# A change to a kernel

A Trainium2 kernel in raw Bass. Each change is traced through the code before it is run; then its result is given, and at the end why.

## The inputs

The reference program's inputs, by name, type and shape:

~~~text
x: float32 [4, 256, 128]
ctx_1024: float32 [4, 256, 128]
fside_1xSxS2_0: float32 [1, 256, 256]
fside_SxS2_0: float32 [256, 256]
mask_Bx1xSxS2_ik1: int32 [4, 1, 256, 256]
mask_BxS2_bk0: bool [4, 256]
g_xattn: float32 [4]
g_ffn: float32 [4]
L0_xattn_adj: float32 [256, 256]
L0_xattn_Wq: float32 [128, 128]
L0_xattn_bq: float32 [128]
L0_xattn_Wk: float32 [128, 128]
L0_xattn_bk: float32 [128]
L0_xattn_Wv: float32 [128, 128]
L0_xattn_bv: float32 [128]
L0_xattn_Wo: float32 [128, 128]
L0_xattn_bo: float32 [128]
L0_ffn_weight: float32 [128, 128]
L0_ffn_bias: float32 [128]
L1_xattn_in_proj_w: float32 [384, 128]
L1_xattn_in_proj_b: float32 [384]
L1_xattn_out_proj_w: float32 [128, 128]
L1_xattn_out_proj_b: float32 [128]
L1_ffn_w_r1: float32 [128, 32]
L1_ffn_b_r1: float32 [32]
L1_ffn_w_r2: float32 [32, 8]
L1_ffn_b_r2: float32 [8]
L1_ffn_w_h1: float32 [128, 32]
L1_ffn_b_h1: float32 [32]
L1_ffn_w_h2: float32 [32, 1]
L1_ffn_b_h2: float32 [1]
L1_ffn_expert_w1: float32 [8, 256, 64]
L1_ffn_expert_b1: float32 [8, 64]
L1_ffn_expert_w2: float32 [8, 64, 384]
L1_ffn_expert_b2: float32 [8, 384]
L1_ffn_w_s1: float32 [256, 64]
L1_ffn_b_s1: float32 [64]
L1_ffn_w_s2: float32 [64, 384]
L1_ffn_b_s2: float32 [384]
L1_ffn_shared_weight: float32 []
L1_ffn_w_f1: float32 [128, 256]
L1_ffn_b_f1: float32 [256]
L1_ffn_w_f2: float32 [256, 128]
L1_ffn_b_f2: float32 [128]
L1_ffn_integration_weight: float32 [128]
L1_ffn_mu: float32 [128]
L2_xattn_Wq: float32 [128, 128]
L2_xattn_bq: float32 [128]
L2_xattn_Wk: float32 [128, 128]
L2_xattn_bk: float32 [128]
L2_xattn_Wv: float32 [128, 128]
L2_xattn_bv: float32 [128]
L2_xattn_Wo: float32 [128, 128]
L2_xattn_bo: float32 [128]
L2_ffn_w_gate: int32 [384, 128]
L2_ffn_w_up: int32 [384, 128]
L2_ffn_w_down: int32 [128, 384]
L3_xattn_Wq: float32 [128, 512]
L3_xattn_Wkv: float32 [128, 1024]
L3_xattn_Wout: float32 [512, 128]
L3_xattn_gm: float32 [128]
L3_xattn_bm: float32 [128]
L3_xattn_gl: float32 [128]
L3_xattn_bl: float32 [128]
L3_ffn_w_gate: float32 [128, 8]
L3_ffn_c_fc: float32 [8, 128, 384]
L3_ffn_c_proj: float32 [8, 192, 128]
~~~

## The kernel

This version passes the check below. Parts that the changes do not touch are left out, as marked.

~~~python
from contextlib import ExitStack
import concourse.bass as bass
from concourse import mybir
P = 128
B, S, D = 4, 256, 128
TOK = B * S
NT = TOK // P
TPB = S // P
NC = TOK // 512
H16, DH = 16, 8
PAD = 32
HG = P // PAD
# ... lines 13 to 15 left out
NE = 8
HID1 = 64
HID2 = 384
FF3 = 384
FA = FF3 // 2
F2 = FA - P
# ... lines 22 to 37 left out
def columns():
    at, table = 0, {}
# ... lines 40 to 76 left out
COL, NCOL = columns()
EDGES = [0, COL["wk1"][0], COL["wr1"][0], COL["wq3"][0], COL["wg"][0], NCOL]
# ... lines 79 to 106 left out
def program(nc, x_in, ctx_in, ctxT_in, w_in, adj_in, mask_in, pad_in, wint_in, out):
    with ExitStack() as stack:
        def sb(name, shape, dt=F32):
            return stack.enter_context(nc.sbuf_tensor(name, shape, dt))
        def sem(name):
            return stack.enter_context(nc.semaphore(name))
        bank = [stack.enter_context(nc.psum_tensor(f"bank{i}", [P, 512], F32)) for i in range(8)]
        W = sb("W", [P, NCOL])
        X = sb("X", [P, NT, D])
        XN = sb("XN", [P, NT, D])
        XT = sb("XT", [P, TOK])
        CT = sb("CT", [P, TOK])
# ... lines 119 to 123 left out
        ARENA = sb("ARENA", [P, 20480])
        RING = sb("RING", [P, 14, 512])
        small = sb("small", [P, 848])
        NMX = sb("NMX", [P, 2 * UNITS])
        SUMS = sb("SUMS", [P, 2 * UNITS])
        def w(name, a=0, b=None, rows=P, row0=0):
            at, width = COL[name]
            return W[row0:row0 + rows, at + a:at + (width if b is None else b)]
        def col(name, i=0, rows=P):
            at = COL["cols"][0] + CI[name][0] + i
            return W[0:rows, at:at + 1]
        ident = w("ident")
        MASK = ARENA[:, 12288:14336].bitcast(I32).rearrange("p (b q k) -> p b q k", b=B, q=TPB)
        ROWS = w("expert_row").bitcast(BF16)
        GATE = small[:, 0:8]
        BQS = small[:, 8:11]
        BKQ = small[:, 576:600].rearrange("p (g i) -> p g i", g=4)
        WARM = small[:, 600:601]
        MINUS = small[:, 608:616]
        NANQ, NANB = small[:, 20:28], small[:, 28:32]
        STAT = small[:, 32:80].rearrange("p (t s) -> p t s", t=NT)
        MV = small[:, 80:96].rearrange("p (t s) -> p t s", t=NT)
        RSTD = small[:, 96:104]
        VE = small[:, 104:112]
        HALF = small[:, 112:120]
        AMAX = small[:, 120:122]
        AMAXR = small[:, 122:124]
        SCL = small[:, 124:126]
        UNS = small[:, 128:129]
        SWC = small[:, 130:131]
        SWI = small[:, 131:132]
        LOG = small[:, 140:204].rearrange("p (t e) -> p t e", t=NT)
        EXPL = small[:, 204:268].rearrange("p (t e) -> p t e", t=NT)
        SEL = small[:, 268:332].rearrange("p (t e) -> p t e", t=NT)
        SELB = small[:, 332:396].rearrange("p (t e) -> p t e", t=NT)
        WT8 = small[:, 396:460].rearrange("p (t e) -> p t e", t=NT)
        DEN = small[:, 468:476]
        RDEN = small[:, 476:484]
        RDEN3 = RDEN.rearrange("p (t o) -> p t o", o=1)
        NML = small[:, 484:492].rearrange("p (t o) -> p t o", o=1)
        IDXF = small[:, 492:508].rearrange("p (t k) -> p t k", t=NT)
        IWH = small[:, 536:537]
        BH2H = small[:, 535:536]
        QS = ARENA[:, 0:8192].bitcast(BF16).rearrange("p (h t) -> p h t", h=H16)
        KS = ARENA[:, 8192:12288].bitcast(BF16).rearrange("p (j t) -> p j t", j=H16 // 2)
        V = ARENA[:, 14336:14336 + NT * VW].rearrange("p (t f) -> p t f", t=NT)
        KFS = [ARENA[:, 15616:15616 + REST], ARENA[:, 15616:15616 + REST], ARENA[:, 12288:12288 + REST]]
        QF = ARENA[:, 16384:16384 + REST]
        KP = ARENA[:, 17152:18304].bitcast(BF16).rearrange("p (w t) -> p w t", w=3)
        QP = ARENA[:, 18304:19456].bitcast(BF16).rearrange("p (w t) -> p w t", w=3)
        Q32 = ARENA[:, 0:8192].rearrange("p (h t) -> p h t", h=H16)
        K32 = ARENA[:, 8192:12288].rearrange("p (j t) -> p j t", j=H16 // 2)
        BOR = small[3 * PAD:P, 720:848]
        ONE_AT = 3 * PAD + DH
        QT3 = ARENA[:, 0:4096].rearrange("p (g t) -> p g t", g=4)
        KT3 = ARENA[:, 4096:12288].rearrange("p (g b k) -> p g b k", g=4, b=B)
        V3 = ARENA[:, 12288:20480].rearrange("p (b t f) -> p b t f", b=B, t=4)
        OTR = XT[:, 0:2 * S].rearrange("p (s q) -> p s q", s=2)
        OTN = XN[:, :, :].rearrange("p t d -> p (t d)").rearrange("p (g q) -> p g q", g=4)
        OTNL = ARENA[:, 18304:19328].rearrange("p (g q) -> p g q", g=4)
        CX = RING[:, 8:10, :].rearrange("p a (t d) -> p (a t) d", d=D)
        XQ = ARENA[:, 19456:19968].bitcast(BF16)
        W8Q = ARENA[:, 19968:20032].bitcast(BF16)
        HIDR = ARENA[:, 0:5120].rearrange("p (e t) -> p e t", e=5)
        NERR = ARENA[:, 8576:9600]
        VEL = ARENA[:, 9600:10624]
        GACC = ARENA[:, 10624:11648]
        BACC = ARENA[:, 11648:12672]
        INT1 = ARENA[:, 12672:13696]
        SLOTS = ([RING[:, i, :] for i in range(12)] + [ARENA[:, 13696 + 512 * i:14208 + 512 * i] for i in range(13)]
                 + [ARENA[:, 5120 + 512 * i:5632 + 512 * i] for i in range(6)])
        RH = ARENA[:, 11648:12672]
        WROW = RING[:, 12, :].bitcast(BF16)
        WBF = small[:, 540:572].bitcast(BF16).rearrange("p (t e) -> p t e", t=NT)
        BE2H = small[:, 508:535]
        XNF = XN[:, :, :].rearrange("p t d -> p (t d)")
# ... lines 200 to 211 stand in the diff
            return SLOTS[SP_SLOTS + UN.index(e)]
        def AT_OF(e):
            return SLOTS[SP_SLOTS + 9 + UN.index(e)]
        def SBANK(n):
            return bank[(0, 1, 7)[n % 3]]
        def TBANK(n):
            return bank[(2, 3, 5)[n % 3]]
        def S_OF(n):
            return RING[:, n % 3, :].rearrange("p (q k) -> p q k", q=2)
        def P_OF(n):
            return RING[:, 3 + n % 4, :]
        def PT_OF(n):
            return RING[:, 7 + n % PT_SLOTS, :]
        def LP_OF(u):
            return RING[:, u % 6, :]
        LPT = RING[:, 6:14, :].rearrange("p a b -> p (a b)").rearrange("p (r h k q) -> p r h k q", r=2, h=2, k=4)
# ... lines 228 to 231 left out
        TMP8 = RING[:, 12, 0:64].rearrange("p (t e) -> p t e", t=NT)
        REST8 = RING[:, 12, 64:128].rearrange("p (t e) -> p t e", t=NT)
        FAR8 = RING[:, 12, 128:192].rearrange("p (t e) -> p t e", t=NT)
        MX2 = small[:, 460:468].rearrange("p (t o) -> p t o", o=1)
        s_ld = [sem(f"s_ld{i}") for i in range(len(EDGES) - 1)]
# ... lines 237 to 243 left out
        s_pool = sem("s_pool")
# ... lines 245 to 249 left out
        s_fa, s_ea = sem("s_fa"), sem("s_ea")
        s_fb, s_eb = sem("s_fb"), sem("s_eb")
        s_fd, s_ed = sem("s_fd"), sem("s_ed")
        s_adjm = sem("s_adjm")
        s_fk, s_ek = sem("s_fk"), sem("s_ek")
# ... lines 255 to 285 left out
        s_tt = {p: sem(f"s_tt{p}") for p in (2, 3)}
        s_t1 = [sem(f"s_t1{p}") for p in range(4)]
        s_t2 = [sem(f"s_t2{p}") for p in range(4)]
        s_p1 = [sem(f"s_p1{p}") for p in range(4)]
        s_p2 = [sem(f"s_p2{p}") for p in range(4)]
        s_a1 = [sem(f"s_a1{p}") for p in range(4)]
        s_a2 = [sem(f"s_a2{p}") for p in range(4)]
        s_pad = sem("s_pad")
        s_nerr = sem("s_nerr")
        s_xnext = sem("s_xnext")
# ... lines 296 to 301 stand in the diff
        s_pj = sem("s_pj")
        s_acc = sem("s_acc")
        s_ot = [sem(f"s_ot{c}") for c in range(NC)]
        s_back = sem("s_back")
        l_s, l_max, l_exp = sem("l_s"), sem("l_max"), sem("l_exp")
        l_t, l_te, l_to = sem("l_t"), sem("l_te"), sem("l_to")
        l_rs, l_pv, l_nm, l_on = sem("l_rs"), sem("l_pv"), sem("l_nm"), sem("l_on")
        l_o, l_x = sem("l_o"), sem("l_x")
        scratch = [nc.dram_tensor(f"scratch{i}", (H16 * 6 * DH, TOK), BF16, kind="Internal").ap() for i in range(6)]
        wrows = nc.dram_tensor("wrows", (NE * NT, P), F32, kind="Internal").ap()
        block = stack.enter_context(nc.Block())
        class Ring:
            def __init__(self, banks, full, empty, full0=0, empty0=0):
                self.banks, self.full, self.empty, self.n = banks, full, empty, 0
                self.full0, self.empty0 = full0, empty0
            def fill(self, eng):
                k = len(self.banks)
                if self.n >= k:
                    eng.wait_ge(self.empty, self.empty0 + self.n - k + 1)
                self.n += 1
                return bank[self.banks[(self.n - 1) % k]]
            def take(self, eng):
                self.n += 1
                eng.wait_ge(self.full, self.full0 + self.n)
                return bank[self.banks[(self.n - 1) % len(self.banks)]]
        def rings():
            return (Ring((6, 7), s_fa, s_ea), Ring((4, 5), s_fb, s_eb),
                    Ring((2, 3), s_fk, s_ek), Ring((0, 1), s_fd, s_ed), Ring((6, 4), s_hf, s_he))
        class Mixed:
            def __init__(self, banks, full):
                self.banks, self.full, self.freed, self.n = banks, full, [], 0
            def fill(self, eng, emptied, value):
                k = len(self.banks)
                if len(self.freed) >= k:
                    eng.wait_ge(*self.freed[-k])
                self.freed.append((emptied, value))
                return bank[self.banks[(len(self.freed) - 1) % k]]
            def drain(self, eng, banks):
                k = len(self.banks)
                for i in range(len(self.freed) - k, len(self.freed)):
                    if self.banks[i % k] in banks:
                        eng.wait_ge(*self.freed[i])
            def take(self, eng):
                self.n += 1
                eng.wait_ge(self.full, self.n)
                return bank[self.banks[(self.n - 1) % len(self.banks)]]
# ... lines 348 to 364 left out
        def loop_rings(ra, rb):
            return Ring((6,), s_fa, s_ea, ra.n, ra.n), Ring((4,), s_fb, s_eb, rb.n, rb.n)
        def half(c):
            return slice(c * 512, (c + 1) * 512)
        @block.sync
        def _(sp):
            sp.dma_start(CT[:, :], ctxT_in).then_inc(s_ldc, 16)
            sp.dma_start(W[:, 0:EDGES[1]], w_in[:, 0:EDGES[1]]).then_inc(s_ld[0], 16)
# ... lines 373 to 377 left out
            def write(side, parts, slots, t0, t1, ready, n_ready, written):
                rows = scratch[side].rearrange("(h i d) t -> i h d t", h=H16, i=6)
                for part in range(3):
                    sp.wait_ge(ready, n_ready + part + 1)
                    for i in slots[part]:
                        sp.dma_start(rows[i][:, :, t0:t1], parts[:, part, t0 - S:t1 - S]).then_inc(written, 16)
            def read(side, dst, t0, t1, written, n_written, done):
                sp.wait_ge(written, n_written)
                rows = scratch[side].rearrange("(j e r) t -> e r j t", e=2, r=6 * DH)
                for e in range(2):
                    sp.dma_start(dst(e)[:, :, t0:t1], rows[e][:, :, t0:t1]).then_inc(done, 16)
# ... lines 389 to 402 left out
            for i in range(1, 5):
                sp.dma_start(W[:, EDGES[i]:EDGES[i + 1]], w_in[:, EDGES[i]:EDGES[i + 1]]).then_inc(s_ld[i], 16)
# ... lines 405 to 413 left out
            sp.wait_ge(s_fa, PV_AT[2] + UNITS // 4)
            sp.dma_start(CX, ctx_in).then_inc(s_ldcx, 16)
            sp.wait_ge(s_wcol, 1)
            sp.dma_start(wrows, WT3T).then_inc(s_wdram, 16)
            sp.wait_ge(s_wdram, 16)
            by_expert = wrows.rearrange("(e t) j -> e (t j)", e=NE)
            for e in range(NE):
                sp.dma_start(WROW3[:, e, :], by_expert[e:e + 1, :].to_broadcast([P, TOK])).then_inc(s_wrow[e], 16)
# ... lines 422 to 426 left out
        def _(pool):
            n_link, n_ln = [0], [0]
            def link(ins):
                n_link[0] += 1
                ins.then_inc(s_pool, 1)
                pool.wait_ge(s_pool, n_link[0])
# ... lines 433 to 478 left out
            def key_parts(a, first=True, second=True):
                pool.wait_ge(s_ek, (6, 10, 12)[a])
# ... lines 481 to 530 left out
            pool.wait_ge(s_ea, XT_AT[2])
# ... lines 532 to 535 left out
            def add1(p, e):
                h, k = half(p % NC), ADDS1[p].index(e)
# ... lines 538 to 546 left out
            def add2(p, e):
                h, k = half(p % NC), ADDS2[p].index(e)
# ... lines 549 to 605 left out
            add1(3, 7)
            add2(3, 6)
            pool.wait_ge(s_int, 2 * NC)
            roots()
            clear_pads()
            query_parts(2)
            reciprocals(2, EARLY_G, LG)
            pool.wait_ge(s_ldw, 16)
            pool.wait_ge(s_s, 3 * UNITS)
            nc.gpsimd.tensor_scalar(WINF, WINT[:, :, :], 1.0 / 127.0, None, ALU.mult).then_inc(s_win, 1)
            root(0, FAST)
# ... lines 617 to 622 stand in the diff
        def _(act):
            ra, rb, rk, rd, rh = rings()
            def empty_xt(cuts=[(0, 512), (512, 1024)]):
                for a, b in cuts:
                    nc.scalar.activation(XT[:, a:b], ra.take(act)[:, 0:b - a], ACT.Copy).then_inc(s_ea, 1)
            def keys(a):
                for t0, t1 in KEY_CUTS:
                    nc.scalar.activation(KFS[a][:, t0 - S:t1 - S], rk.take(act)[:, 0:t1 - t0], ACT.Identity,
                                         bias=col(f"bk{a}")).then_inc(s_ek, 1)
            def first_keys(a, g0, g1):
                for g in range(g0, g1):
                    nc.scalar.activation(K32[:, 2 * g:2 * g + 2, 0:P],
                                         rk.take(act)[:, 0:S].rearrange("p (k c) -> p k c", k=2), ACT.Identity,
                                         bias=BKQ[:, g, a:a + 1]).then_inc(s_ek, 1)
            def first_queries(a, g0, g1, ring, done):
                for g in range(g0, g1):
                    nc.scalar.activation(Q32[:, 2 * g:2 * g + 2, 0:P],
                                         ring.take(act)[:, 0:S].rearrange("p (k c) -> p k c", k=2), ACT.Identity,
                                         bias=BKQ[:, g, 3 + a:4 + a], scale=float(DH) ** -0.5).then_inc(done, 1)
            def later_xt():
                for t0, t1 in LATER:
                    nc.scalar.activation(XT[:, t0:t1], rh.take(act)[:, 0:t1 - t0], ACT.Copy).then_inc(s_he, 1)
# ... lines 645 to 648 left out
            def values(c0, c1, ring, done):
                for c in range(c0, c1):
                    nc.scalar.activation(V[:, 4 * c:4 * c + 4, 0:D],
                                         ring.take(act)[:, :].rearrange("p (t f) -> p t f", t=4),
                                         ACT.Copy).then_inc(done, 1)
            def out_row(ring, done):
                nc.scalar.activation(BOR, ring.take(act)[3 * PAD:P, 0:D], ACT.Copy).then_inc(done, 1)
            def last_xt(c):
                nc.scalar.activation(XT[:, half(c)], rk.take(act)[:, :], ACT.Copy).then_inc(s_ek, 1)
            def latents():
                for G in range(LG + 2):
                    if G < LG:
                        for j in range(4):
# ... lines 662 to 665 left out
                            nc.scalar.activation(LP_OF(u), bank[j][:, :], ACT.Exp, bias=NMX[:, u:u + 1],
                                                 accum_out=SUMS[:, u:u + 1]).then_inc(l_exp, 1)
                    if G >= 2:
# ... lines 669 to 672 left out
                        nc.scalar.activation(OTN3[:, H % 4, :], bank[7][:, 0:S], ACT.Copy).then_inc(l_on, 1)
                    if 1 <= G < LG + 1:
# ... lines 675 to 677 left out
                        for j in (1, 3):
                            u = 4 * E + j
                            act.wait_ge(l_t, u + 1)
                            nc.scalar.activation(LPT_OF(E, j % 2)[:, :, j // 2 * P:j // 2 * P + P],
                                                 bank[4 + u % 3][:, :].rearrange("p (k q) -> p k q", k=4),
                                                 ACT.Copy).then_inc(l_te, 1)
            def attention(a):
                three = a == 3
                base = UNITS * a
                if not three:
# ... lines 688 to 691 left out
                    if a == 1:
                        values(0, NC, ra, s_ea)
                    empty_xt([(0, S)])
                    first_queries(a, 0, 2, rk, s_ek)
                    later_xt()
                else:
                    for c in range(NC):
                        nc.scalar.activation(CT[:, half(c)], ra.take(act)[:, :], ACT.Identity,
                                             bias=col("bm"), scale=col("gm")).then_inc(s_ea, 1)
                    for m in range(8):
                        g, c = m // 2, m % 2
                        nc.scalar.activation(KT3[:, g, 2 * c:2 * c + 2, 0:S],
                                             ra.take(act)[:, :].rearrange("p (b k) -> p b k", b=2),
                                             ACT.Copy).then_inc(s_ea, 1)
                    for t in range(NT):
                        nc.scalar.activation(V3[:, t // 2, t % 2, :], ra.take(act)[:, :],
                                             ACT.Copy).then_inc(s_ea, 1)
                    for c in range(NC):
                        nc.scalar.activation(XT[:, half(c)], ra.take(act)[:, :], ACT.Identity,
                                             bias=col("bl"), scale=col("gl")).then_inc(s_ea, 1)
                    for m in range(8):
                        g, c = m // 2, m % 2
                        nc.scalar.activation(KT3[:, g, 2 * c:2 * c + 2, S:2 * S],
                                             ra.take(act)[:, :].rearrange("p (b k) -> p b k", b=2),
                                             ACT.Copy).then_inc(s_ea, 1)
                    for t in range(NT):
                        nc.scalar.activation(V3[:, t // 2, 2 + t % 2, :], ra.take(act)[:, :],
                                             ACT.Copy).then_inc(s_ea, 1)
                    for m in range(8):
                        g, c = m // 2, m % 2
                        nc.scalar.activation(QT3[:, g, half(c)], ra.take(act)[:, :], ACT.Copy,
                                             scale=float(DH8) ** 0.5).then_inc(s_ea, 1)
# ... lines 724 to 728 left out
                for t in range(UNITS + OTR_T):
# ... lines 730 to 748 left out
                    if 0 <= u < UNITS and u % 4 == 2:
                        n = base + u
                        act.wait_ge(s_t, n + 1)
                        if u >= PT_SLOTS:
                            act.wait_ge(s_fa, PV_AT[a] + (u - PT_SLOTS) // 4 + 1)
                        nc.scalar.activation(PT_OF(n), TBANK(n)[:, :], ACT.Copy).then_inc(s_te, 1)
                    if t >= OTR_T and (t - OTR_T) % 4 == 0 and (t - OTR_T) // 4 < UNITS // 4:
# ... lines 756 to 760 left out
                        nc.scalar.activation(OTR[:, G % 2, :], src[:, 0:S], ACT.Copy).then_inc(s_ea, 1)
                ra.n += la.n
            act.wait_ge(s_ld[0], 16)
# ... lines 764 to 771 left out
            act.wait_ge(s_ld[2], 16)
            act.wait_ge(s_kw, 96 * 3)
            empty_xt()
            for c in range(NC):
                nc.scalar.activation(RH[0:32, half(c)], ra.take(act)[0:32, :], ACT.Gelu,
                                     bias=col("br1", rows=32)).then_inc(s_ea, 1)
# ... lines 778 to 780 left out
            def hidden(p, js):
                h = half(p % NC)
                for j in js:
                    rows = P if j < 4 else HID1
                    nc.scalar.activation(HIDR[0:rows, j, h], r6.take(act)[0:rows, :], ACT.Gelu,
                                         bias=col("be1", j, rows=rows)).then_inc(s_h[p], 1)
# ... lines 787 to 807 left out
            def refine(p):
                h = half(p % NC)
                for j, (name, i, rows) in enumerate((("bh1", 0, 32), ("bf1", 0, P), ("bf1", 1, P))):
                    nc.scalar.activation(HIDR[0:rows, j, h], r6.take(act)[0:rows, :], ACT.Gelu,
                                         bias=col(name, i, rows=rows)).then_inc(s_rf[p], 1)
# ... lines 813 to 884 left out
            for c in range(NC):
                for h in range(3):
                    nc.scalar.activation(SG[:, h, half(c)], ra.take(act)[:, :], ACT.Silu).then_inc(s_ea, 1)
# ... lines 888 to 891 left out
            for k in range(3 * NE):
                if k == 3 * 3:
                    act.wait_ge(s_fb, ROWS_AT + 1)
                    nc.scalar.activation(WT3T, bank[(4, 5)[ROWS_AT % 2]][0:NE * NT, 0:P], ACT.Copy).then_inc(s_wcol, 1)
                src = ra.take(act)
                if k >= 4:
                    act.wait_ge(s_ed, HU_AT + k - 3)
                nc.scalar.activation(RING[:, k % 4, :], src[:, :], ACT.Silu).then_inc(s_ea, 1)
            act.wait_ge(s_acc, 1)
            nc.scalar.activation(OUTT[:, half(0)], bank[2][:, :], ACT.Copy).then_inc(s_ot[0], 1)
        @block.tensor
        def _(pe):
            ra, rb, rk, rd, rh = rings()
            n_xn = [0]
            def product(ring, terms, sem_full, cols=None):
                bk = ring.fill(pe)
                for i, (lhsT, rhs) in enumerate(terms):
                    m = lhsT.shape[-1]
                    mm = nc.tensor.matmul(bk[0:m, 0:rhs.shape[-1]], lhsT, rhs, start=(i == 0),
                                          stop=(i == len(terms) - 1))
                mm.then_inc(sem_full, 1)
            def turn(src, t0=0, t1=NT, ring=ra, full=s_fa):
                for t in range(t0, t1):
                    if (t - t0) % 4 == 0:
                        bk = ring.fill(pe)
                    pe.wait_ge(s_xn, NT * n_xn[0] + t + 1)
                    i = (t - t0) % 4
                    mm = nc.tensor.transpose(bk[:, i * P:(i + 1) * P], src[:, t, :], ident)
                    if i == 3 or t == t1 - 1:
                        mm.then_inc(full, 1)
                if t1 == NT:
                    n_xn[0] += 1
            def rehearse(n, bk=bank[0]):
                for _ in range(n):
                    nc.tensor.matmul(bk[:, 0:3 * P], ident, W[:, 0:3 * P], start=True, stop=True)
            def biases():
                at = COL["cols"][0] + CI["bk0"][0]
# ... lines 929 to 942 left out
            def first_keys(a, g0, g1):
                for g in range(g0, g1):
                    heads(rk.fill(pe)[:, 0:S], f"wk{a}", g, CT[:, 0:S]).then_inc(s_fk, 1)
            def first_queries(a, g0, g1, ring, full):
                for g in range(g0, g1):
                    heads(ring.fill(pe)[:, 0:S], f"wq{a}", g, XT[:, 0:S]).then_inc(full, 1)
# ... lines 949 to 952 left out
            def values(a, c0, c1, ring, full):
                for c in range(c0, c1):
# ... lines 955 to 959 left out
                    mm.then_inc(full, 1)
            def out_row(a, ring, full):
# ... lines 962 to 965 left out
                nc.tensor.matmul(o, w("ones", 0, PAD, rows=1), w(f"bo{a}", rows=1), start=False,
                                 stop=True).then_inc(full, 1)
# ... lines 968 to 1017 left out
            def attention(a):
                three = a == 3
                base = UNITS * a
                if not three:
# ... lines 1022 to 1029 left out
                    pe.wait_ge(s_ea, ra.n)
                    first_queries(a, 0, 2, rk, s_fk)
                else:
                    for part in range(2):
                        src = CT if part == 0 else XT
                        turn(CX if part == 0 else XN)
                        pe.wait_ge(s_ea, ra.n)
# ... lines 1037 to 1044 left out
                pe.wait_ge(s_ea, ra.n)
                if rd.n:
                    pe.wait_ge(s_ed, rd.n)
                pe.wait_ge(s_eb, rb.n)
# ... lines 1049 to 1053 left out
                for t in range(UNITS + SEL_T):
# ... lines 1055 to 1058 left out
                    if t < UNITS and b == 0 and t % 2 == 0:
                        if j == 0 and g < 2:
                            pe.wait_ge(s_ek, rk.n - 1 + g)
# ... lines 1062 to 1101 left out
                    if 0 <= u < UNITS:
                        n = base + u
                        if u == 0:
                            pe.wait_ge(s_ek, rk.n)
# ... lines 1106 to 1119 left out
                    if t >= OUT_T and (t - OUT_T) % 16 < TPB and (t - OUT_T) // 16 < B - 1:
                        q = (t - OUT_T) % 16
                        if q == 0:
                            pe.wait_ge(s_eb, rb.n + lb.n)
# ... lines 1124 to 1129 left out
                        if q == TPB - 1:
                            mm.then_inc(s_fb, 1)
                    k = t - PV_T
                    if k >= 0 and k % 4 <= 1 and k // 4 < UNITS // 4:
# ... lines 1134 to 1149 left out
                        if part == 1:
                            mm.then_inc(s_fa, 1)
                            otr_at[G] = ra.n + la.n
                    for G in range(UNITS // 4):
# ... lines 1154 to 1159 left out
                        else:
                            bk = lb.fill(pe)
                            pe.wait_ge(s_ea, otr_at[G])
# ... lines 1163 to 1172 left out
                        mm.then_inc(s_fb, 1)
                    if t == UNITS + PV_T - 2:
                        pe.wait_ge(s_eb, rb.n + lb.n - 1)
# ... lines 1176 to 1180 left out
                        pe.wait_ge(s_eb, rb.n + lb.n)
# ... lines 1182 to 1184 left out
                        mm.then_inc(s_fb, 1)
# ... lines 1186 to 1188 left out
                pe.wait_ge(s_ea, ra.n)
                pe.wait_ge(s_eb, rb.n)
                pe.wait_ge(s_max, 2 * (base + UNITS))
            pe.wait_ge(s_ld[0], 16)
# ... lines 1193 to 1195 left out
            pe.wait_ge(s_ld[1], 16)
# ... lines 1197 to 1203 left out
            for c in range(NC):
# ... lines 1205 to 1210 left out
                mm.then_inc(s_fb, 1)
            attention(1)
            pe.wait_ge(s_ld[2], 16)
# ... lines 1214 to 1216 left out
            at = ra.n
            for c in range(NC):
                pe.wait_ge(s_ea, at - 1 + c)
                product(ra, [(w("wr1"), XT[:, half(c)])], s_fa)
            r6, rw = six_banks(), weight_ring()
            def router():
                pe.wait_ge(s_ea, ra.n)
# ... lines 1224 to 1228 left out
                mm.then_inc(s_fb, 1)
            def weight_rows():
                pe.wait_ge(s_wt, 1)
                for c in range(NC):
                    bk = rb.fill(pe)
                    for i in range(4):
                        mm = nc.tensor.transpose(bk[0:3 * NE, i * P:(i + 1) * P], XN[:, 4 * c + i, 0:3 * NE], ident)
                    mm.then_inc(s_fb, 1)
            def weights(p, es):
                for e in es:
                    bk = rw.fill(pe, s_t1[p] if p < NC else s_tt[p], nth(e))
                    nc.tensor.matmul(bk[:, :], ROWS[0:3 * NE, e * P:(e + 1) * P], WROW[0:3 * NE, half(p % NC)],
                                     start=True, stop=True).then_inc(s_fw, 1)
# ... lines 1242 to 1253 left out
            def control(p, part, es, emptied):
                for e in es:
# ... lines 1256 to 1259 left out
                    nc.tensor.matmul(bk[:, :], w("we2", f, f + D, rows=HID1, row0=r),
                                     HIDR[r:r + HID1, j, half(p % NC)], start=True, stop=True).then_inc(s_f6, 1)
# ... lines 1262 to 1274 left out
            def halting(p):
# ... lines 1276 to 1278 left out
                nc.tensor.matmul(bk[:, :], w("wh2", rows=32), HIDR[0:32, 0, h], start=True, stop=True).then_inc(s_f6, 1)
# ... lines 1280 to 1293 left out
            pe.wait_ge(s_eb, rb.n)
# ... lines 1295 to 1315 left out
            weights(1, (6, 7))
            gates(1, (6, 7))
            hidden(2, (0, 1, 2, 3, 4))
            weights(2, (0, 1))
# ... lines 1320 to 1325 left out
            weights(2, (2, 3))
# ... lines 1327 to 1330 left out
            weights(2, (4, 5))
            betas(2, (2, 3, 4, 5))
            weights(2, (6, 7))
# ... lines 1334 to 1341 left out
            weights(3, (0, 1))
            gates(3, (2, 3))
            betas(2, (6, 7))
            weights(3, (2, 3))
# ... lines 1346 to 1350 left out
            weights(3, (4, 5))
# ... lines 1352 to 1354 left out
            weights(3, (6, 7))
# ... lines 1356 to 1360 left out
            for c in range(NC):
                if c == 1:
                    r6.drain(pe, (0, 2, 3, 6, 7))
                    first_keys(2, 0, 2)
                    values(2, 0, 1, ra, s_fa)
                pe.wait_ge(s_int, NC + c + 1)
                bk = rb.fill(pe)
# ... lines 1368 to 1370 left out
                mm.then_inc(s_fb, 1)
            values(2, 1, NC, ra, s_fa)
            first_keys(2, 2, NG)
            out_row(2, ra, s_fa)
            pe.wait_ge(s_ld[3], 16)
            attention(2)
            rehearse(2)
            turn(XN, 0, 4)
            turn(XN, 4, NT)
            at = ra.n
            pe.wait_ge(s_win, 1)
            for c in range(NC):
                pe.wait_ge(s_ea, at - 1 + c)
                for h in range(3):
                    product(ra, [(WINF[:, 0, h * P:(h + 1) * P], XT[:, half(c)])], s_fa)
                    product(rd, [(WINF[:, 1, h * P:(h + 1) * P], XT[:, half(c)])], s_fd)
            at = rd.n
            for t in range(NT):
                pe.wait_ge(s_ed, at if t >= 4 else at - 3)
                product(rb, [(HU[:, h, t * P:(t + 1) * P], WINF[:, 2, h * P:(h + 1) * P]) for h in range(3)], s_fb)
            attention(3)
            pe.wait_ge(s_ld[4], 16)
            scores = rb.fill(pe)
            def route(t0, t1):
                for t in range(t0, t1):
# ... lines 1396 to 1421 stand in the diff
                chosen = SEL.rearrange("p t e -> p (t e)")
                nc.tensor.matmul(bk[:, 0:NT * NE], w("before"), chosen, start=True, stop=False)
                for d in range(1, NT):
                    mm = nc.tensor.matmul(bk[:, d * NE:NT * NE], w("ones"), chosen[:, 0:(NT - d) * NE],
                                          start=False, stop=(d == NT - 1))
                mm.then_inc(s_fb, 1)
            def weight_rows():
# ... lines 1429 to 1459 stand in the diff
                for i in range(4):
                    mm = nc.tensor.transpose(bank[c][:, i * P:(i + 1) * P], OUTT[:, (4 * c + i) * P:(4 * c + i + 1) * P],
                                             ident)
                mm.then_inc(s_back, 1)
        @block.vector
        def _(dve):
            ra, rb, rk, rd, rh = rings()
            n_link, n_ln, n_xn = [0], [0], [0]
            def chain(ins):
                n_link[0] += 1
# ... lines 1470 to 1472 left out
            def link(ins):
                chain(ins)
                settle()
# ... lines 1476 to 1483 left out
            def normalise(src, dst, a, b, last=True):
                n_ln[0] += 1
                dve.wait_ge(s_rstd, n_ln[0])
                for t in range(a, b):
                    ins = nc.vector.tensor_scalar(dst[:, t, :], src[:, t, :], MV[:, t, 0:1], RSTD[:, t:t + 1],
                                                  ALU.subtract, ALU.mult)
                    if last:
# ... lines 1491 to 1494 left out
            def layernorm(src, dst, last=True):
                statistics(src, 0, NT)
                normalise(src, dst, 0, NT, last)
# ... lines 1498 to 1501 left out
            def written():
                dve.wait_ge(s_eb, rb.n)
            def mask_terms(b0, b1, done):
                n = slice(TPB * b0, TPB * b1)
# ... lines 1506 to 1526 left out
            def latents():
                def gathered(b):
                    dve.wait_ge(l_o, b + 1)
                    for q in range(TPB):
                        residual(6, 2 * b + q, bank[7][:, q * D:(q + 1) * D], l_x)
# ... lines 1532 to 1569 left out
            def attention(a):
# ... lines 1571 to 1586 left out
                for t in range(UNITS + SEL_T):
# ... lines 1588 to 1607 left out
                    if 0 <= u < UNITS and u % 4 != 2:
                        n = base + u
                        dve.wait_ge(s_t, n + 1)
                        if u >= PT_SLOTS:
                            dve.wait_ge(s_fa, PV_AT[a] + (u - PT_SLOTS) // 4 + 1)
# ... lines 1613 to 1617 left out
                    for G in range(UNITS // 4):
# ... lines 1619 to 1627 left out
                        if G == LG - 1:
                            src = bank[1]
                            dve.wait_ge(s_ea, PV_AT[a] + LG)
                        nc.vector.tensor_tensor(dst[:, G % 4, :], OTR[:, GG % 2, :], src[:, 0:S],
                                                ALU.mult).then_inc(s_eb, 1)
                    if t == WO_T:
                        if a == 0:
                            dve.wait_ge(s_he, HE_AT[0] + HE_N[0] - 2)
                        else:
                            dve.wait_ge(s_ea, PV_AT[a] - 1)
                        rows = w(f"wo{a}", 3 * P, 4 * P, rows=PAD, row0=3 * PAD)
                        nc.vector.scalar_tensor_tensor(rows, BOR, w("ident", ONE_AT, ONE_AT + 1, rows=PAD,
                                                                    row0=3 * PAD), rows, ALU.mult,
# ... lines 1641 to 1661 left out
            def logits():
                src = rb.take(dve)
                nc.vector.tensor_copy(LOG.rearrange("p t e -> p (t e)"), src[:, 0:NT * NE]).then_inc(s_eb, 1)
                dve.wait_ge(s_eb, rb.n)
                link(nc.vector.tensor_reduce(NML[:, :, 0], LOG, AX.X, ALU.max, negate=True))
                nc.vector.tensor_tensor(LOG, LOG, NML.to_broadcast([P, NT, NE]), ALU.add).then_inc(s_log, 1)
            def top2(n):
                iota = w("iota").rearrange("p (o e) -> p o e", o=1).to_broadcast([P, NT, NE])
                dve.wait_ge(s_log, n)
                link(nc.vector.tensor_scalar(TMP8, LOG, 0.0, float(NE), ALU.is_lt, ALU.mult))
                link(nc.vector.tensor_tensor(TMP8, TMP8, iota, ALU.add))
                link(nc.vector.tensor_reduce(IDXF[:, :, 0], TMP8, AX.X, ALU.min))
                link(nc.vector.tensor_tensor(SEL, iota, IDXF[:, :, 0:1].to_broadcast([P, NT, NE]), ALU.is_equal))
                link(nc.vector.scalar_tensor_tensor(REST8, SEL, -BIG, LOG, ALU.mult, ALU.add))
                link(nc.vector.tensor_reduce(MX2[:, :, 0], REST8, AX.X, ALU.max))
                if n == 1:
                    nc.vector.scalar_tensor_tensor(FAR8, MX2.to_broadcast([P, NT, NE]), -0.5, LOG, ALU.mult,
                                                   ALU.add).then_inc(s_far, 1)
                link(nc.vector.tensor_tensor(TMP8, REST8, MX2.to_broadcast([P, NT, NE]), ALU.is_lt))
                link(nc.vector.scalar_tensor_tensor(TMP8, TMP8, float(NE), iota, ALU.mult, ALU.add))
                link(nc.vector.tensor_reduce(IDXF[:, :, 1], TMP8, AX.X, ALU.min))
                link(nc.vector.tensor_tensor(SELB, iota, IDXF[:, :, 1:2].to_broadcast([P, NT, NE]), ALU.is_equal))
                nc.vector.tensor_tensor(SEL, SEL, SELB, ALU.add).then_inc(s_sel, 1)
# ... lines 1685 to 1687 left out
            at = COL["cols"][0] + CI["bq0"][0]
            dve.wait_ge(s_ld[0], 16)
            nc.vector.tensor_scalar(BQS, W[:, at:at + 3], float(DH) ** -0.5, None, ALU.mult).then_inc(s_bkq, 1)
# ... lines 1691 to 1721 left out
            dve.wait_ge(s_ea, XT_AT[0])
# ... lines 1723 to 1733 left out
            dve.wait_ge(s_ld[2], 16)
# ... lines 1735 to 1741 left out
            dve.wait_ge(s_ea, XT_AT[2])
# ... lines 1743 to 1760 left out
            def spread():
                for c in range(NC):
                    nc.vector.tensor_copy(WROW[0:3 * NE, half(c)], rb.take(dve)[0:3 * NE, :]).then_inc(s_eb, 1)
            def first(p, es):
# ... lines 1765 to 1927 left out
            for c in range(NC):
                src = rb.take(dve)
# ... lines 1930 to 1936 left out
            for c in range(NC):
                for h in range(3):
# ... lines 1939 to 1941 left out
                    src = rd.take(dve)
                    dve.wait_ge(s_ea, SILU_AT[0] + k + 1)
                    nc.vector.tensor_tensor(HU[:, h, half(c)], src[:, :], SG[:, h, half(c)],
                                            ALU.mult).then_inc(s_ed, 1)
            for t in range(NT):
                residual(5, t, rb.take(dve)[:, 0:D])
            written()
            attention(3)
            logits()
            def weights():
                dve.wait_ge(s_el, 3)
                link(nc.vector.tensor_reduce(DEN, EXPL, AX.X, ALU.add))
                link(nc.vector.reciprocal(RDEN, DEN))
                dve.wait_ge(s_sel, 2)
                link(nc.vector.tensor_tensor(WT8, EXPL, SEL, ALU.mult))
                link(nc.vector.tensor_tensor(WT8, WT8, RDEN3.to_broadcast([P, NT, NE]), ALU.mult))
# ... lines 1958 to 1991 stand in the diff
                dve.wait_ge(s_back, c + 1)
                nc.vector.scalar_tensor_tensor(X[:, 4 * c:4 * c + 4, :],
                                               bank[c][:, :].rearrange("p (t d) -> p t d", t=4), GATE[:, 7:8],
                                               X[:, 4 * c:4 * c + 4, :], ALU.mult, ALU.add).then_inc(s_x, 1)
def counts():
    group = UNITS // 4
    pv = [1]
    xt0 = pv[0] + group + 2
    pv.append(xt0 + 1 + NC + 1)
    xt1 = pv[1] + group + 2
    n = xt1 + 2
    pv.append(n + NC + 2)
    n = pv[2] + group + 2
    silu = [n]
    n += 6 + (2 + 8 + 8) * 2 + 8
    silu.append(n)
    return pv, [xt0, None, xt1], silu
PV_AT, XT_AT, SILU_AT = counts()
_att = UNITS // 4 + B
RB_AT = [0, _att + NC, 2 * _att + NC + 1 + 2 * NC, 3 * _att + NC + 1 + 2 * NC + NT]
OUT_AT = [[RB_AT[a] + g + 1 + len([b for b in range(B) if OUT_T + 16 * b < SEL_T + 4 * g]) for g in range(16)]
# ... lines 2013 to 2020 stand in the diff
    def put(name, a, at=0, row0=0):
        a = np.asarray(a)
        packed[row0:row0 + a.shape[0], COL[name][0] + at:COL[name][0] + at + a.shape[1]] = a
    def put_col(name, a, i=0, row0=0):
        a = np.asarray(a).reshape(-1, 1)
        put("cols", a, CI[name][0] + i, row0)
    i = np.arange(P)
    put("ident", (i[:, None] == i[None, :]))
    put("ones", np.ones((P, P)))
    put("before", (i[:, None] < i[None, :]))
# ... lines 2031 to 2049 left out
    for a, (wq, bq, wk, bk, wv, bv, wo, bo) in enumerate(att):
# ... lines 2051 to 2062 left out
    put("wr2", get("L1_ffn_b_r2").reshape(1, NE), row0=32)
# ... lines 2064 to 2097 left out
    fc = np.concatenate([fc[:, :, :, 0:P].reshape(NE, D, 2 * P), fc[:, :, :, P:].reshape(NE, D, 2 * F2)], axis=2)
    put("wfc", fc.transpose(1, 0, 2).reshape(D, NE * FF3))
# ... lines 2100 to 2134 left out
~~~

## The check

Each version is built for the chip and then run in the instruction-level simulator with its race detector on. The run must end, and the outputs must be finite and agree with the reference within bounds. A version can fail by a data race, a semaphore race, a deadlock, NaN or inf, wrong values, a read of memory that it has not written, or a refusal by the build. The simulator fills memory that was never written with NaN and refuses most reads of bytes that still belong to an earlier tile.

## Change 1, to the kernel above

~~~diff
--- before.py
+++ after.py
@@ -200,12 +200,14 @@
         SG = ARENA[:, 0:3072].rearrange("p (h t) -> p h t", h=3)
         HU = ARENA[:, 3072:6144].rearrange("p (h t) -> p h t", h=3)
         WINF = ARENA[:, 6144:6144 + 3 * HID2].rearrange("p (k h) -> p k h", k=3)
-        HG3 = ARENA[:, 0:4 * 1536].rearrange("p (s t) -> p s t", s=4)
-        HW3 = ARENA[:, 6144:6144 + 3 * 1536].rearrange("p (s t) -> p s t", s=3)
-        WROW3 = ARENA[:, 10752:10752 + NE * TOK].rearrange("p (e t) -> p e t", e=NE)
-        OUTT = ARENA[:, 18944:19968]
-        WT3 = ARENA[:, 19968:20032]
-        WT3T = ARENA[0:NE * NT, 20032:20160]
+        HG3 = ARENA[:, 0:3 * 3072].rearrange("p (s t) -> p s t", s=3)
+        HW3 = [ARENA[:, 9216:12288], RING[:, 4:10, :].rearrange("p a t -> p (a t)")]
+        WROW3 = ARENA[:, 12288:12288 + NE * TOK].rearrange("p (e t) -> p e t", e=NE)
+        OUTT = RING[:, 10:12, :].rearrange("p a t -> p (a t)")
+        WT3 = RING[:, 13, 0:64]
+        WT3T = RING[0:NE * NT, 13, 64:64 + P]
+        SWAP = small[:, 640:640 + F2]
+        WFC3 = w("wfc").rearrange("p (e f) -> p e f", e=NE)
         def SP_OF(p, e):
             return SLOTS[(9 * p + UN.index(e)) % SP_SLOTS]
         def GT_OF(e):
@@ -296,6 +298,7 @@
         s_int = sem("s_int")
         s_win = sem("s_win")
         s_fw = sem("s_fw")
+        s_pairs = sem("s_pairs")
         s_wcol, s_wdram = sem("s_wcol"), sem("s_wdram")
         s_wrow = [sem(f"s_wrow{e}") for e in range(NE)]
         s_hw = sem("s_hw")
@@ -617,6 +620,14 @@
             root(FAST, NT)
             for _ in range(3):
                 root()
+            pool.wait_ge(s_ld[4], 16)
+            for e in range(0, NE, 2):
+                up_even, gate_odd = WFC3[:, e, 2 * P + F2:FF3], WFC3[:, e + 1, 2 * P:2 * P + F2]
+                link(nc.gpsimd.tensor_copy(SWAP, up_even))
+                link(nc.gpsimd.tensor_copy(up_even, gate_odd))
+                link(nc.gpsimd.tensor_copy(gate_odd, SWAP))
+                nc.gpsimd.tensor_copy(w("wpj", (2 * e + 1) * D, (2 * e + 2) * D, rows=F2, row0=F2),
+                                      w("wpj", (2 * e + 3) * D, (2 * e + 4) * D, rows=F2, row0=F2)).then_inc(s_pairs, 1)
             root(0, FAST)
             root(FAST, NT)
         @block.scalar
@@ -1396,26 +1407,19 @@
                     mm = nc.tensor.matmul(scores[:, t * NE:(t + 1) * NE], XT[:, t * P:(t + 1) * P], w("wg"),
                                           start=True, stop=True)
                 return mm
-            def up_half(e, c):
-                f = e * FF3
-                product(ra, [(w("wfc", f, f + P), XT[:, half(c)])], s_fa)
-                product(rd, [(w("wfc", f + P, f + 2 * P), XT[:, half(c)])], s_fd)
-            def up(e):
-                for c in range(NC):
-                    if e == 0 and c == 1:
-                        turn(XN, 4, NT, rk, s_fk)
-                        rehearse(2, bank[rb.banks[rb.n % 2]])
-                        pe.wait_ge(s_ek, rk.n)
-                        route(4, NT).then_inc(s_fb, 1)
-                    up_half(e, c)
-                f = e * FF3 + 2 * P
-                for ring, full in ((ra, s_fa), (rd, s_fd)):
-                    bk = ring.fill(pe)
-                    for c in range(NC):
-                        mm = nc.tensor.matmul(bk[F2 * c:F2 * c + F2, :], w("wfc", f, f + F2), XT[:, half(c)],
-                                              start=True, stop=True)
-                    mm.then_inc(full, 1)
-                    f += F2
+            def up(p, i):
+                if i < 4:
+                    e, c = 2 * p + i // 2, i % 2
+                    product(ra, [(WFC3[:, e, 0:P], XT[:, half(c)])], s_fa)
+                    product(rd, [(WFC3[:, e, P:2 * P], XT[:, half(c)])], s_fd)
+                else:
+                    product(ra, [(WFC3[:, 2 * p, 2 * P:FF3], XT[:, half(i - 4)])], s_fa)
+                    product(rd, [(WFC3[:, 2 * p + 1, 2 * P:FF3], XT[:, half(i - 4)])], s_fd)
+            def gate_rest():
+                turn(XN, 4, NT, rk, s_fk)
+                rehearse(2, bank[rb.banks[rb.n % 2]])
+                pe.wait_ge(s_ek, rk.n)
+                route(4, NT).then_inc(s_fb, 1)
             def places():
                 pe.wait_ge(s_sel, 2)
                 bk = rb.fill(pe)
@@ -1429,31 +1433,39 @@
                 pe.wait_ge(s_eb, rb.n)
                 bk = rb.fill(pe)
                 nc.tensor.matmul(bk[0:NE * NT, 0:P], WT3, ident, start=True, stop=True).then_inc(s_fb, 1)
-            def down(e):
-                pe.wait_ge(s_hw, 3 * (e + 1))
-                for c in range(NC):
-                    nc.tensor.matmul(bank[2 + c][:, :], w("wpj", 2 * e * D, (2 * e + 1) * D),
-                                     HW3[:, e % 3, half(c)], start=(e == 0), stop=False)
-                for c in range(NC):
-                    mm = nc.tensor.matmul(bank[2 + c][:, :],
-                                          w("wpj", (2 * e + 1) * D, (2 * e + 2) * D, rows=F2, row0=F2 * c),
-                                          HW3[F2 * c:F2 * c + F2, e % 3, TOK:TOK + 512], start=False,
-                                          stop=(e == NE - 1))
-                    if c == 0 and e == NE - 1:
-                        mm.then_inc(s_acc, 1)
-                mm.then_inc(s_acc if e == NE - 1 else s_pj, 1)
+            def down(p, c, j):
+                first, last = p == 0 and j == 0, j == 2
+                at = 4 * p + (2 if last else j)
+                lhsT = w("wpj", (4 * p + (1 if last else 2 * j)) * D, (4 * p + (2 if last else 2 * j + 1)) * D)
+                pe.wait_ge(s_hw, at + 2 if last else at + 1)
+                return nc.tensor.matmul(bank[2 + c][:, :], lhsT, HW3[p % 2][:, j * TOK + 512 * c:j * TOK + 512 * c + 512],
+                                        start=first, stop=last and p == NE // 2 - 1)
+            def down_pair(p):
+                for j in range(3):
+                    for c in range(NC):
+                        mm = down(p, c, j)
+                mm.then_inc(s_pj, 1)
             pe.wait_ge(s_ek, rk.n)
             route(0, 4)
             pe.wait_ge(l_x, 2 * B)
-            for e in range(NE):
-                up(e)
-                if e == 1:
+            pe.wait_ge(s_pairs, NE // 2)
+            for p in range(NE // 2):
+                for i in range(6):
+                    if p == 0 and i == 1:
+                        gate_rest()
+                    up(p, i)
+                    if p == 1 and i == 2:
+                        weight_rows()
+                if p == 0:
                     places()
-                if e == 2:
-                    weight_rows()
-                for k in DOWN_AT[e]:
-                    down(k)
-            down(NE - 1)
+                if p == 2:
+                    down_pair(0)
+            down_pair(1)
+            down_pair(2)
+            for c in range(NC):
+                for j in range(3):
+                    mm = down(3, c, j)
+                mm.then_inc(s_acc, 1)
             pe.wait_ge(s_ed, rd.n)
             for c in range(NC):
                 pe.wait_ge(s_ot[c], 1)
@@ -1958,34 +1970,36 @@
                 places = rb.take(dve)[:, 0:NT * NE].rearrange("p (t e) -> p t e", t=NT)
                 nc.vector.scalar_tensor_tensor(WT3.rearrange("p (e t) -> p t e", e=NE), places, float(CAP), WT8, ALU.is_lt,
                                                ALU.mult).then_inc(s_eb, 1)
-            def gated(e):
-                if e >= 4:
-                    dve.wait_ge(s_hw, 3 * (e - 3))
-                for i in range(3):
-                    k = 3 * e + i
-                    src = rd.take(dve)
-                    dve.wait_ge(s_ea, SILU_AT[1] + k + 1)
-                    nc.vector.tensor_tensor(HG3[:, e % 4, i * 512:(i + 1) * 512], src[:, :], RING[:, k % 4, :],
-                                            ALU.mult).then_inc(s_ed, 1)
-            def weighted(e):
-                if e >= 3:
-                    dve.wait_ge(s_pj, e - 2)
+            def gated(p, i):
+                if p >= 3:
+                    dve.wait_ge(s_hw, 4 * (p - 2))
+                src = rd.take(dve)
+                k = 6 * p + i
+                dve.wait_ge(s_ea, SILU_AT[1] + k + 1)
+                nc.vector.tensor_tensor(HG3[:, p % 3, i * 512:(i + 1) * 512], src[:, :], RING[:, k % 4, :],
+                                        ALU.mult).then_inc(s_ed, 1)
+            def weighted(p, i):
+                if p >= 2:
+                    dve.wait_ge(s_pj, p - 1)
+                e = 2 * p + i % 2
+                r = slice(0, P) if i < 2 else slice(F2 * (i - 2), F2 * (i - 2) + F2)
+                a = min(i, 2) * TOK
                 dve.wait_ge(s_wrow[e], 16)
-                dve.wait_ge(s_ed, HU_AT + 3 * e + 3)
-                nc.vector.tensor_tensor(HW3[:, e % 3, 0:TOK], HG3[:, e % 4, 0:TOK], WROW3[:, e, :],
+                dve.wait_ge(s_ed, HU_AT + 6 * p + (2, 4, 6, 6)[i])
+                nc.vector.tensor_tensor(HW3[p % 2][r, a:a + TOK], HG3[r, p % 3, a:a + TOK], WROW3[r, e, :],
                                         ALU.mult).then_inc(s_hw, 1)
-                for c in range(NC):
-                    r = slice(F2 * c, F2 * c + F2)
-                    nc.vector.tensor_tensor(HW3[r, e % 3, TOK:TOK + 512], HG3[r, e % 4, TOK:TOK + 512],
-                                            WROW3[r, e, half(c)], ALU.mult).then_inc(s_hw, 1)
-            for e in range(NE):
-                gated(e)
-                if e == 0:
-                    top2(2)
-                if e == 1:
-                    weights()
-                for k in WEIGHTED_AT[e]:
-                    weighted(k)
+            for p in range(NE // 2):
+                for i in range(6):
+                    gated(p, i)
+                    if p == 0 and i == 2:
+                        top2(2)
+                    if p == 0 and i == 5:
+                        weights()
+                    if p >= 2 and 1 <= i <= 4:
+                        weighted(2 * p - 4, i - 1)
+                if p >= 2:
+                    for i in range(4):
+                        weighted(2 * p - 3, i)
             dve.wait_ge(s_acc, 2)
             nc.vector.tensor_copy(OUTT[:, half(1)], bank[3][:, :]).then_inc(s_ot[1], 1)
             for c in range(NC):
@@ -2013,8 +2027,6 @@
           for a in range(3)]
 HU_AT = 3 * NC
 ROWS_AT = RB_AT[3] + 2
-WEIGHTED_AT = [[], [], [], [0], [1, 2], [3, 4], [5, 6], [7]]
-DOWN_AT = [[], [], [], [], [0], [1, 2], [3, 4], [5, 6]]
 def pack(inputs):
     import numpy as np
     packed = np.zeros((P, NCOL), np.float32)
~~~

### Trace

1. Hunks in order.
- Buffers: `HG3` becomes ARENA 0:9216 (3 slots of 3072). `HW3` becomes ARENA 9216:12288 and RING 4:10. `WROW3` moves to ARENA 12288:20480, `OUTT` to RING 10:12, `WT3` and `WT3T` to RING 13. New are `SWAP` (small 640:704) and the view `WFC3`.
- New semaphore `s_pairs`.
- GpSimd: per even `e`, three linked copies exchange columns of `wfc`; a fourth copies rows 64:128 of a `wpj` block and increments `s_pairs`.
- PE: `up(p, i)`, `gate_rest`.
- PE: `down(p, c, j)`, `down_pair`, a new loop, a wait on `s_pairs`; banks 2 and 3, `s_hw`, `s_pj`, `s_acc`.
- DVE: `gated(p, i)`, `weighted(p, i)`, a new loop.
- `WEIGHTED_AT` and `DOWN_AT` are removed.

2. Exchange. FA=192, F2=64. `up_even` is expert e columns 320:384, `gate_odd` is expert e+1 columns 256:320. Afterwards e's 256:384 holds [gate_e | gate_e+1] and e+1's holds [up_e | up_e+1], which `up` reads for i=4,5. Each `link` waits for completion, so the three copies are ordered, and the next trip's `SWAP` write follows the previous read. `SWAP` ends at 704, above `MINUS` (616) and below `BOR` (720). All operands are SBUF, legal on GpSimd. The load is covered by `pool.wait_ge(s_ld[4], 16)`, EDGES[4] being `wg`.

3. `wpj` copy. The old `down` read block 2e+1 at `row0=F2 * c` for both c, so rows 0:64 and 64:128 both hold expert e's tail. The copy puts block 2e+3 rows 64:128 into block 2e+1 rows 64:128; with e=2p that is block 4p+1, which `down` takes for j=2. For j=0,1 it takes blocks 4p and 4p+2, the main blocks of experts 2p and 2p+1. PE waits `s_pairs` ≥ 4; only GpSimd increments it, four times. The block following on GpSimd, `root(0, FAST)`, is delayed only by these copies, which wait on nothing but the load.

4. Layout of the hidden values. `gated(p, i)` writes HG3 columns i·512: expert 2p at 0:1024, expert 2p+1 at 1024:2048, tails at 2048:3072 with rows 0:64 for 2p. `weighted` i=0,1: e=2p+i, a=0,1024. i=2: e=2p, rows 0:64; i=3: e=2p+1, rows 64:128; a=2048. All three operands use the same `r`, so both SBUF inputs start on one partition. Values line up with step 3.

5. Counts. `s_ed` waits HU_AT+6p+(2,4,6,6) match the gated writes needed. DVE order of `weighted`: p=2 gives pair 0 (after gated i=1..4) then pair 1; p=3 gives pair 2, then pair 3. So `s_hw` is 4P+i+1 after weighted(P,i). `down` waits 4p+1, 4p+2, 4p+4 for j=0,1,2: exact. `gated(3, ·)` waits `s_hw` ≥ 4 before overwriting slot 0: pair 0 has been read. `weighted(2)` waits `s_pj` ≥ 1 (down_pair(0) read HW3[0]); `weighted(3)` waits ≥ 2. Fill total stays 24, as ACT's `range(3 * NE)` needs.

6. Deadlock around `weight_rows`? PE calls it after fill k=8; ACT at `k == 3 * 3` waits `s_fb` ROWS_AT+1. It needs `s_eb` ≥ rb.n, that is DVE `weights()` after gated k=5, which needs `places()` after fill k=5. PE fill k=8 needs rd empties up to k=6, done after `weights()`. No cycle. The rb order (scores, places, rows) is unchanged, so ROWS_AT holds. `gate_rest` comes after fill k=0 as before, and `top2(2)` after gated k=2 as before.

7. Deadlock around `down`? PE fills through k=17, then down_pair(0) needs `s_hw` 4, reached after gated k=16. DVE then does k=17 and pair 1 with no PE need, then k=18,19, then weighted(2,0) needs `s_pj` 1, already given. PE fills k=18..23 need gated k≤21, interleaved with weighted(2,·), free. Then down_pair(1) gives `s_pj` 2, weighted(3) proceeds. The chain ends; `s_acc` reaches 1 for bank 2, then 2 for bank 3.

8. PSUM. Banks 2 and 3 each get one `start=True` (p=0, j=0), all writes full 128×512. They are first written after `s_hw` ≥ 1, which descends from `logits()` and `route(4, NT)` behind `pe.wait_ge(s_ek, rk.n)`, so the rk use of those banks is over. ACT reads bank 2 at `s_acc` 1 while PE writes bank 3 only. `s_pj` on the last matmul is sound, since the Trainium skill, "TensorE: Matmul & The Clock Gate", states that matmuls complete in program order.

9. Do new RING uses collide with older ones? Silu uses RING 0..3, disjoint from 4:10. `LPT` (RING 6:14), `LP_OF` (0..5) and `CX` (8:10) belong to attention(3); PE waits `l_x` 2B before any `up`, and every new write descends from later PE work. `top2` temporaries are RING 12, columns 0:192, apart from `OUTT` (10:12) and slot 13. `WT3` 0:64 and `WT3T` 64:192 do not overlap. `WT3` is written by DVE after `rb.take` of places, `WT3T` by ACT after `s_fb`, both behind PE's `l_x` wait.

10. ARENA. `WROW3` now covers V3 (12288:20480) and `OTNL`; the DMA waits `s_wcol`, behind `weight_rows`, behind `l_x` 8, which follows the last PV and output matmuls. HG3 covers QT3 and part of KT3, HW3[0] the rest of KT3, readers being PE score matmuls finished before the `s_fd` increments that gate DVE. The three ARENA ranges are disjoint and end at 20480. The definition of `OTN3` is left out, as are lines 228 to 231.

11. Same-engine neighbours on DVE. weighted(p,2) and (p,3) write disjoint partitions of the same columns. HG3 slots 0,1,2 for p=0,1,2 overwrite nothing live; slot 0 at p=3 is closed in step 5. Read after write from `gated` is closed by the `s_ed` wait. Is `s_ed` a mixed semaphore? Only DVE increments it in this phase. `s_hw` increments all come from DVE in order.

12. Do earlier readers of the exchanged weights exist? `route(0, 4)` reads `wg` only, before the `s_pairs` wait; `wfc` and `wpj` are first read after it. `scores` transposes and `biases` touch other columns. `rehearse` reads W 0:384, below EDGES[4]. Could the GpSimd block sit too late, behind a `root` that needs expert work? It precedes the last `root(0, FAST)`, which serves the normalisation before the experts, so it cannot depend on them.

13. `OUTT` half 0 is written by ACT after `s_acc` 1, half 1 by DVE after `s_acc` 2; RING 10:12 does not touch HW3[1] (4:10), which down(3,1,·) still reads. The final transposes into bank 0,1 follow `pe.wait_ge(s_ed, rd.n)` and `s_ot[c]`.

14. Weighing. No printed line yields a race, a cycle or a wrong index. The riskiest new access is DVE's rewrite of HW3[1] in RING 4:10 by weighted(3,·) while PE may read pair 1 there, closed by `dve.wait_ge(s_pj, p - 1)`; next is the in-place weight exchange, closed by `pe.wait_ge(s_pairs, NE // 2)`. The forecast is a pass.

Verdict before the run: it passes the check (chance of passing: 80 in 100).

### Result

The version failed with a data race.

~~~text
RaceCondition: Serialization hazard (Pool instruction with Q7 core 0 reading SBUF partitions 64-79 then Pool instruction with Q7 core 4 reading SBUF partitions 64-79): the earlier instruction is Pool instruction #204 and engine Pool is only synchronized with Pool instructions through #203 when the current instruction issues; two Q7 cores both reading, or both writing, the same 16 SBUF partitions at the same time can corrupt data and hang the Pool engine (seen on trn2 hardware). Make the Pool engine wait for the earlier instruction's completion before it issues the current one.
Earlier instruction:
I-652 :  PL TensorCopy wait:S[s_pool]>=37 out=[dt.float32@W_set+990955:[[15275, 64], [1, 128]]] in=[dt.float32@W_set+991211:[[15275, 64], [1, 128]]]  update:S[s_pairs]++1
Current instruction:
I-653 :  PL TensorCopy out=[dt.float32@small_set+640:[[848, 128], [1, 64]]] in=[dt.float32@W_set+11243:[[15275, 128], [1, 64]]]  update:S[s_pool]++1
~~~

## Trying a fix

Instruction #204 (I-652) is the fourth copy of a trip: its `rows=F2, row0=F2` operands are partitions 64 to 127, and the offsets 991211 and 990955 differ by 256, two blocks of D. A Pool compute instruction counts its cores from the operand's start partition, so core 0 takes 64-79. The next trip's `SWAP` copy (I-653) spans 128 partitions, so there core 4 takes 64-79. The three linked copies are waited for, hence "through #203"; the fourth only increments `s_pairs`, and GpSimd goes straight on. That added unlinked copy sets the fault off. GpSimd must wait for its completion before any next instruction, including the `root(0, FAST)` after the last trip. Waiting on `s_pairs` itself inside the loop covers every trip and keeps the count that PE awaits.

~~~diff
--- before.py
+++ after.py
@@ -629,4 +629,5 @@
                 nc.gpsimd.tensor_copy(w("wpj", (2 * e + 1) * D, (2 * e + 2) * D, rows=F2, row0=F2),
                                       w("wpj", (2 * e + 3) * D, (2 * e + 4) * D, rows=F2, row0=F2)).then_inc(s_pairs, 1)
+                pool.wait_ge(s_pairs, e // 2 + 1)
             root(0, FAST)
             root(FAST, NT)
~~~

The trips have e = 0, 2, 4, 6, so the waits are for 1, 2, 3 and 4, each met by the copy just issued; the next Pool instruction then starts after it. Each later increment is ordered after the preceding wait, and PE still awaits 4, so no semaphore race or cycle arises. `s_pool` and `n_link` are untouched. The remaining risk is a second fault in the new buffers or in left-out lines, hidden because this race stopped the run. Chance of passing: 85 in 100.

The patched version passed the check.

The pass confirms that waiting for each `wpj` copy removes the reported overlap and that the waits bring no deadlock or semaphore race; the patched version was not run on a chip. The patch cures the fault and keeps the whole change. It gives up the overlap of that copy with the next Pool instruction. The try says that GpSimd must wait before any next instruction, `root(0, FAST)` included. That is stricter than the message: for this hazard a wait is needed only where another core takes the same partitions, both reading or both writing. The wait after the last trip was not tested alone, and the body of `root(0, FAST)` is left out, so whether it is needed there is not shown.

## Why change 1 failed

The Trainium skill, "GPSIMD Engine Reference", states that consecutive Pool instructions are no barrier between Q7 cores; the rule on two cores sharing partitions comes from the message, which reports corruption and hangs seen on trn2. Before the change this point held no copies. The printed unlinked `WINF` instruction starts at partition 0, so each core keeps its own 16 partitions there.

The trace in hindsight. Step 2 stopped short: "Each `link` waits for completion, so the three copies are ordered, and the next trip's `SWAP` write follows the previous read." That is true of the bytes of `SWAP`, but it skips the fourth copy, which stands between the trips outside `link`. Step 3 followed `s_pairs` only to PE's wait and did not ask what GpSimd issues next within the loop. Order was sought only where bytes are shared, whereas this hazard goes by partitions and cores.

Step 3 also says the copies "wait on nothing but the load"; they wait on `s_pool` too. Step 12 speaks of "`scores` transposes"; `route` fills `scores` by matmul. Step 11 looked at same-engine neighbours on DVE alone, not on GpSimd, so step 14's "No printed line yields a race" is false. Step 14 does rank the in-place exchange second, but weighs it only against PE's reads, not its first copy against the fourth copy of the trip before. The counts of steps 4 to 7 hold.

To carry over. A newly added instruction can be either of the two. Disjoint bytes and an increment that only another engine waits on do not order the pair.
